# Subject-conditioned residual matmul: half of the residual folded into the weights as an identity, weight picking moved to VectorE, PSUM evacuation split between VectorE and ScalarE

A Trainium2 kernel in raw Bass, reviewed for correctness before it was run.

## The reference

~~~python
import numpy as np
import jax
import jax.numpy as jnp
def _softmax(x, axis=-1):
    return jax.nn.softmax(x, axis=axis)
def _gelu(x):
    return jax.nn.gelu(x, approximate=True)
def _silu(x):
    return jax.nn.silu(x)
def _sigmoid(x):
    return jax.nn.sigmoid(x)
def _layernorm(x, axis=-1, eps=1e-05):
    m = jnp.mean(x, axis=axis, keepdims=True)
    v = jnp.var(x, axis=axis, keepdims=True)
    return (x - m) / jnp.sqrt(v + eps)
def _scatter_add(tgt, idx, src, axis=0):
    return tgt.at[idx].add(src)
def _segment_sum(src, seg, n):
    return jax.ops.segment_sum(src, seg, n)
kernel_name = 'mk_cond_resid_d1_seqx_r2_f87d8e'
def setup_inputs(seed: int=0):
    np.random.seed(seed)
    _w = jnp.asarray
    def _rec_inputs():
        import jax
        import jax.numpy as jnp
        _rk = jax.random.key(seed)
        x = -7.109e-05 + 0.9999 * jax.random.normal(jax.random.fold_in(_rk, 1), (128, 128, 1024), jnp.float32)
        _lenS = 128 - jax.random.randint(jax.random.fold_in(_rk, 7), (128,), 0, max(1, 128 // 4) + 1, jnp.int32)
        _lenS2 = 128 - jax.random.randint(jax.random.fold_in(_rk, 8), (128,), 0, max(1, 128 // 4) + 1, jnp.int32)
        itok_B_0_7 = jax.random.randint(jax.random.fold_in(_rk, 11), (128,), 0, 8, jnp.int32)
        return (x, itok_B_0_7)
    x, itok_B_0_7 = _rec_inputs()
    def _L0_cond_setup():
        import jax, jax.numpy as jnp
        import numpy as np
        B, C, D, T, N_SUBJECTS = (128, 128, 128, 1024, 8)
        key = jax.random.key(seed)
        kx, ks, kw = jax.random.split(key, 3)
        x = jax.random.normal(kx, (B, C, T), dtype=jnp.float32)
        subjects = jax.random.randint(ks, (B,), 0, N_SUBJECTS, dtype=jnp.int64)
        weights = jax.random.normal(kw, (N_SUBJECTS, C, D), dtype=jnp.float32) * (1.0 / C ** 0.5)
        return {'x': x, 'subjects': subjects, 'weights': weights}
    _L0_cond_all = _L0_cond_setup()
    _L0_cond_in = {k: v for k, v in _L0_cond_all.items() if k in ('weights',)}
    del _L0_cond_all
    return {'x': x, 'itok_B_0_7': itok_B_0_7, 'L0_cond_weights': _L0_cond_in['weights']}
def reference(x, itok_B_0_7, L0_cond_weights):
    import jax
    import jax.numpy as jnp
    def _L0_cond_ref(x, subjects, weights):
        import jax, jax.numpy as jnp
        import numpy as np
        B, C, D, T, N_SUBJECTS = (128, 128, 128, 1024, 8)
        w = weights[subjects]
        out = jnp.einsum('bct,bcd->bdt', x, w)
        return out
    x = x + _L0_cond_ref(x, itok_B_0_7, L0_cond_weights)
    return x
_drawn_inputs = setup_inputs
def setup_inputs(seed=0):
    import zlib
    import numpy as np
    out = dict(_drawn_inputs(seed))
    spreads = {}
    factors = {}
    for name, (base, spread) in spreads.items():
        noise = np.random.default_rng([zlib.crc32(name.encode()), seed]).standard_normal(out[name].shape)
        drawn = base * np.exp(spread * noise) if base else spread * noise
        out[name] = jnp.asarray(drawn.astype(out[name].dtype))
    for name, factor in factors.items():
        out[name] = (out[name] * factor).astype(out[name].dtype)
    return out
~~~

## The kernel before

This version passed the check below.

~~~python
import numpy as np
import concourse.bass as bass
from concourse import mybir
from contextlib import ExitStack
PSUM_BANK_COLS = 512
DMA_INC = 16
SLOTS = 12
PICK_AHEAD = 4
PRODUCTS = 2
def subject_residual_kernel(nc, x, subjects, weights, out):
    f32, i32 = mybir.dt.float32, mybir.dt.int32
    B, C, T = x.shape
    S, _, D = weights.shape
    assert C == D == nc.NUM_PARTITIONS
    H, R = C // 2, 2
    TILES = B // 2
    LAPS, REST = divmod(TILES, SLOTS)
    assert LAPS and SLOTS % PRODUCTS == 0 and REST % PRODUCTS == 0 and REST == PICK_AHEAD
    BANKS = T // PSUM_BANK_COLS
    LOW, HIGH = slice(0, H), slice(H, C)
    add = mybir.AluOpType.add
    x_of_tile = x.rearrange("(n a) (h r) t -> n (a h) (r t)", a=2, r=R)
    out_of_tile = out.rearrange("(n a) (h r) t -> n (a h) (r t)", a=2, r=R)
    with ExitStack() as ctx:
        x_ring = ctx.enter_context(nc.sbuf_tensor("x_ring", [C, SLOTS, R, T], f32))
        weight_halves = ctx.enter_context(nc.sbuf_tensor("weight_halves", [C, S // 2, R, D], f32))
        weight_bank = ctx.enter_context(nc.sbuf_tensor("weight_bank", [C, S, R, D], f32))
        weight_ring = ctx.enter_context(nc.sbuf_tensor("weight_ring", [C, SLOTS, R, D], f32))
        crossed = ctx.enter_context(nc.sbuf_tensor("crossed", [C, 2, T], f32))
        subject_row = ctx.enter_context(nc.sbuf_tensor("subject_row", [1, B], i32))
        product = [[ctx.enter_context(nc.psum_tensor(f"product{i}_{a}", [D, T], f32)) for a in range(2)]
                   for i in range(PRODUCTS)]
        subjects_in = ctx.enter_context(nc.semaphore("subjects_in"))
        weights_in = ctx.enter_context(nc.semaphore("weights_in"))
        bank_low = ctx.enter_context(nc.semaphore("bank_low"))
        bank_high = ctx.enter_context(nc.semaphore("bank_high"))
        x_in = [ctx.enter_context(nc.semaphore(f"x_in{s}")) for s in range(SLOTS)]
        x_out = [ctx.enter_context(nc.semaphore(f"x_out{s}")) for s in range(SLOTS)]
        picked = ctx.enter_context(nc.semaphore("picked"))
        multiplied = ctx.enter_context(nc.semaphore("multiplied"))
        summed = ctx.enter_context(nc.semaphore("summed"))
        copied = ctx.enter_context(nc.semaphore("copied"))
        joined = ctx.enter_context(nc.semaphore("joined"))
        block = ctx.enter_context(nc.Block())
        @block.sync
        def _(sp):
            def load(tile, slot, stored):
                sp.wait_ge(x_out[slot], stored)
                sp.dma_start(x_ring[:, slot, :, :], x_of_tile[bass.ds(tile, 1)]).then_inc(x_in[slot], DMA_INC)
            sp.dma_start(weight_halves[:, :, :, :],
                         weights.rearrange("(i a) (h r) d -> (a h) i (r d)", a=2, r=R)).then_inc(weights_in, DMA_INC)
            for slot in range(SLOTS):
                sp.dma_start(x_ring[:, slot, :, :], x_of_tile[slot]).then_inc(x_in[slot], DMA_INC)
            with sp.Fori(1, LAPS) as lap:
                for slot in range(SLOTS):
                    load(lap * SLOTS + slot, slot, lap * DMA_INC)
            for slot in range(REST):
                load(LAPS * SLOTS + slot, slot, DMA_INC * LAPS)
        @block.vector
        def _(dve):
            def sums(tile, slot):
                low, high = product[slot % PRODUCTS]
                dve.wait_ge(multiplied, tile + 1)
                dve.tensor_tensor(x_ring[LOW, slot, 0, :], low[LOW, :], x_ring[LOW, slot, 0, :], add)
                dve.tensor_tensor(x_ring[HIGH, slot, 0, :], high[HIGH, :], x_ring[HIGH, slot, 0, :], add)
                dve.tensor_tensor(x_ring[LOW, slot, 1, :], low[HIGH, :], x_ring[LOW, slot, 1, :], add).then_inc(summed, 1)
            dve.sem_inc(summed, PRODUCTS)
            dve.wait_ge(weights_in, DMA_INC)
            for i in range(S // 2):
                for place, parity in ((0, 0), (1, 1)):
                    cols = slice(place * H, (place + 1) * H)
                    dve.tensor_copy(weight_bank[LOW, 2 * i, :, cols], weight_halves[LOW, i, :, parity::2])
                    last = dve.tensor_copy(weight_bank[LOW, 2 * i + 1, :, cols], weight_halves[HIGH, i, :, parity::2])
            last.then_inc(bank_low, 1)
            with dve.Fori(0, LAPS) as lap:
                for slot in range(SLOTS):
                    sums(lap * SLOTS + slot, slot)
            for slot in range(REST):
                sums(LAPS * SLOTS + slot, slot)
        @block.scalar
        def _(act):
            def cross(tile, slot):
                act.wait_ge(multiplied, tile + 1)
                act.copy(crossed[HIGH, slot % 2, :], product[slot % PRODUCTS][1][LOW, :]).then_inc(copied, 1)
            def store(tile, slot):
                act.wait_ge(summed, tile + (PRODUCTS + 1))
                act.wait_ge(joined, tile + 1)
                act.dma_start(out_of_tile[bass.ds(tile, 1)], x_ring[:, slot, :, :]).then_inc(x_out[slot], DMA_INC)
            def step(tile, slot):
                act.wait_ge(joined, tile - 1)
                cross(tile, slot)
                store(tile - 1, (slot - 1) % SLOTS)
            act.dma_start(subject_row[0:1, :], subjects.rearrange("(one b) -> one b", one=1)).then_inc(subjects_in, DMA_INC)
            act.sem_inc(copied, PRODUCTS)
            act.wait_ge(weights_in, DMA_INC)
            for i in range(S // 2):
                for place, parity in ((0, 1), (1, 0)):
                    cols = slice(place * H, (place + 1) * H)
                    act.copy(weight_bank[HIGH, 2 * i, :, cols], weight_halves[LOW, i, :, parity::2])
                    last = act.copy(weight_bank[HIGH, 2 * i + 1, :, cols], weight_halves[HIGH, i, :, parity::2])
            last.then_inc(bank_high, 1)
            cross(0, 0)
            cross(1, 1)
            store(0, 0)
            for slot in range(2, SLOTS):
                act.wait_ge(joined, slot - 1)
                cross(slot, slot)
                store(slot - 1, slot - 1)
            with act.Fori(1, LAPS) as lap:
                for slot in range(SLOTS):
                    step(lap * SLOTS + slot, slot)
            for slot in range(REST):
                step(LAPS * SLOTS + slot, slot)
            store(TILES - 1, REST - 1)
            for slot in range(SLOTS):
                act.wait_ge(x_out[slot], DMA_INC * (LAPS + (slot < REST)))
        @block.gpsimd
        def _(pool):
            def pick(tile, slot):
                for a, half in enumerate((LOW, HIGH)):
                    subject = pool.value_load(subject_row[0:1, bass.ds(tile * 2 + a, 1)], min_val=0, max_val=S - 1)
                    done = pool.tensor_copy(weight_ring[half, slot, :, :], weight_bank[half, bass.ds(subject, 1), :, :])
                done.then_inc(picked, 1)
            def join(tile, slot):
                pool.wait_ge(copied, tile + (PRODUCTS + 1))
                pool.tensor_tensor(x_ring[HIGH, slot, 1, :], crossed[HIGH, slot % 2, :], x_ring[HIGH, slot, 1, :],
                                   add).then_inc(joined, 1)
            pool.wait_ge(subjects_in, DMA_INC)
            pool.wait_ge(bank_low, 1)
            pool.wait_ge(bank_high, 1)
            for tile in range(PICK_AHEAD):
                pick(tile, tile)
            with pool.Fori(0, LAPS) as lap:
                for slot in range(SLOTS):
                    join(lap * SLOTS + slot, slot)
                    pick(lap * SLOTS + (slot + PICK_AHEAD), (slot + PICK_AHEAD) % SLOTS)
            for slot in range(REST):
                join(LAPS * SLOTS + slot, slot)
        @block.tensor
        def _(pe):
            def multiply(tile, slot, landed):
                pe.wait_ge(picked, tile + 1)
                pe.wait_ge(summed, tile + 1)
                pe.wait_ge(copied, tile + 1)
                pe.wait_ge(x_in[slot], landed)
                for n in range(BANKS):
                    cols = slice(n * PSUM_BANK_COLS, (n + 1) * PSUM_BANK_COLS)
                    for r in range(R):
                        for a, half in enumerate((LOW, HIGH)):
                            last = pe.matmul(product[slot % PRODUCTS][a][:, cols], weight_ring[half, slot, r, :],
                                             x_ring[half, slot, r, cols], start=r == 0, stop=r == R - 1,
                                             tile_position=(a * H, 0))
                last.then_inc(multiplied, 1)
            with pe.Fori(0, LAPS) as lap:
                for slot in range(SLOTS):
                    multiply(lap * SLOTS + slot, slot, lap * DMA_INC + DMA_INC)
            for slot in range(REST):
                multiply(LAPS * SLOTS + slot, slot, DMA_INC * (LAPS + 1))
def kernel(x, itok_B_0_7, L0_cond_weights):
    import concourse.bacc as bacc
    from concourse.bass_utils import run_bass_kernel_spmd
    nc = bacc.Bacc("TRN2", target_bir_lowering=False, num_devices=1)
    arrays = {"x": np.ascontiguousarray(x), "subjects": np.ascontiguousarray(itok_B_0_7),
              "weights": np.ascontiguousarray(L0_cond_weights)}
    given = [nc.dram_tensor(name, a.shape, mybir.dt.from_np(a.dtype), kind="ExternalInput").ap()
             for name, a in arrays.items()]
    out = nc.dram_tensor("out", arrays["x"].shape, mybir.dt.float32, kind="ExternalOutput").ap()
    subject_residual_kernel(nc, *given, out)
    return run_bass_kernel_spmd(nc, [arrays], core_ids=[0]).results[0]["out"]
~~~

## The change

The change removes the GpSimd join and the `crossed` buffer. An identity block is added to the prepared weights, so for half of the output rows the matmul itself yields x plus the product, and ScalarE only has to copy those rows out of PSUM. VectorE adds the residual for the other half and also takes over picking each tile's weights, four tiles ahead. Weight preparation shrinks to two strided copies per engine, and TensorE relies on `summed` rather than a per-tile wait on `picked`.

~~~diff
--- before.py
+++ after.py
@@ -14,34 +14,36 @@
     assert C == D == nc.NUM_PARTITIONS
     H, R = C // 2, 2
     TILES = B // 2
     LAPS, REST = divmod(TILES, SLOTS)
-    assert LAPS and SLOTS % PRODUCTS == 0 and REST % PRODUCTS == 0 and REST == PICK_AHEAD
+    assert LAPS and SLOTS % PRODUCTS == 0 and REST % PRODUCTS == 0 and REST == PICK_AHEAD > PRODUCTS
     BANKS = T // PSUM_BANK_COLS
     LOW, HIGH = slice(0, H), slice(H, C)
+    EVEN, ODD = slice(0, H), slice(H, D)
+    EVENS, ODDS = slice(0, S, 2), slice(1, S, 2)
     add = mybir.AluOpType.add
     x_of_tile = x.rearrange("(n a) (h r) t -> n (a h) (r t)", a=2, r=R)
     out_of_tile = out.rearrange("(n a) (h r) t -> n (a h) (r t)", a=2, r=R)
     with ExitStack() as ctx:
         x_ring = ctx.enter_context(nc.sbuf_tensor("x_ring", [C, SLOTS, R, T], f32))
         weight_halves = ctx.enter_context(nc.sbuf_tensor("weight_halves", [C, S // 2, R, D], f32))
         weight_bank = ctx.enter_context(nc.sbuf_tensor("weight_bank", [C, S, R, D], f32))
         weight_ring = ctx.enter_context(nc.sbuf_tensor("weight_ring", [C, SLOTS, R, D], f32))
-        crossed = ctx.enter_context(nc.sbuf_tensor("crossed", [C, 2, T], f32))
+        eye = ctx.enter_context(nc.sbuf_tensor("eye", [C, H], f32))
         subject_row = ctx.enter_context(nc.sbuf_tensor("subject_row", [1, B], i32))
         product = [[ctx.enter_context(nc.psum_tensor(f"product{i}_{a}", [D, T], f32)) for a in range(2)]
                    for i in range(PRODUCTS)]
         subjects_in = ctx.enter_context(nc.semaphore("subjects_in"))
         weights_in = ctx.enter_context(nc.semaphore("weights_in"))
-        bank_low = ctx.enter_context(nc.semaphore("bank_low"))
+        eye_low = ctx.enter_context(nc.semaphore("eye_low"))
+        eye_high = ctx.enter_context(nc.semaphore("eye_high"))
         bank_high = ctx.enter_context(nc.semaphore("bank_high"))
         x_in = [ctx.enter_context(nc.semaphore(f"x_in{s}")) for s in range(SLOTS)]
         x_out = [ctx.enter_context(nc.semaphore(f"x_out{s}")) for s in range(SLOTS)]
         picked = ctx.enter_context(nc.semaphore("picked"))
         multiplied = ctx.enter_context(nc.semaphore("multiplied"))
         summed = ctx.enter_context(nc.semaphore("summed"))
         copied = ctx.enter_context(nc.semaphore("copied"))
-        joined = ctx.enter_context(nc.semaphore("joined"))
         block = ctx.enter_context(nc.Block())
         @block.sync
         def _(sp):
             def load(tile, slot, stored):
@@ -55,92 +57,82 @@
                 for slot in range(SLOTS):
                     load(lap * SLOTS + slot, slot, lap * DMA_INC)
             for slot in range(REST):
                 load(LAPS * SLOTS + slot, slot, DMA_INC * LAPS)
+        @block.gpsimd
+        def _(pool):
+            pool.memset(eye[:, :], 0.0)
+            for begin, made in ((0, eye_low), (H, eye_high)):
+                half = slice(begin, begin + H)
+                pool.affine_select(eye[half, :], eye[half, :], pattern=[[-1, H]], base=0, channel_multiplier=1,
+                                   compare_op=mybir.AluOpType.not_equal, fill=1.0).then_inc(made, 1)
         @block.vector
         def _(dve):
+            def bank(half, source, subjects_of):
+                return dve.tensor_copy(
+                    weight_bank[half, subjects_of, :, :].rearrange("h i r (q k) -> h i r q k", q=2),
+                    weight_halves[source, :, :, :].rearrange("h i r (k q) -> h i r q k", q=2))
+            def add_eye(half, row, columns):
+                cells = weight_bank[half, :, row, columns]
+                return dve.tensor_tensor(cells, cells, eye[half, :].rearrange("h (s k) -> h s k", s=1).broadcast_to(
+                    (H, S, H)), add)
+            def pick(tile, slot):
+                for a, half in enumerate((LOW, HIGH)):
+                    subject = dve.value_load(subject_row[0:1, bass.ds(tile * 2 + a, 1)], min_val=0, max_val=S - 1)
+                    done = dve.tensor_copy(weight_ring[half, slot, :, :], weight_bank[half, bass.ds(subject, 1), :, :])
+                return done
             def sums(tile, slot):
                 low, high = product[slot % PRODUCTS]
                 dve.wait_ge(multiplied, tile + 1)
                 dve.tensor_tensor(x_ring[LOW, slot, 0, :], low[LOW, :], x_ring[LOW, slot, 0, :], add)
-                dve.tensor_tensor(x_ring[HIGH, slot, 0, :], high[HIGH, :], x_ring[HIGH, slot, 0, :], add)
-                dve.tensor_tensor(x_ring[LOW, slot, 1, :], low[HIGH, :], x_ring[LOW, slot, 1, :], add).then_inc(summed, 1)
+                dve.tensor_tensor(x_ring[HIGH, slot, 1, :], high[HIGH, :], x_ring[HIGH, slot, 1, :], add).then_inc(summed, 1)
             dve.sem_inc(summed, PRODUCTS)
             dve.wait_ge(weights_in, DMA_INC)
-            for i in range(S // 2):
-                for place, parity in ((0, 0), (1, 1)):
-                    cols = slice(place * H, (place + 1) * H)
-                    dve.tensor_copy(weight_bank[LOW, 2 * i, :, cols], weight_halves[LOW, i, :, parity::2])
-                    last = dve.tensor_copy(weight_bank[LOW, 2 * i + 1, :, cols], weight_halves[HIGH, i, :, parity::2])
-            last.then_inc(bank_low, 1)
+            bank(LOW, LOW, EVENS)
+            bank(LOW, HIGH, ODDS)
+            dve.wait_ge(eye_low, 1)
+            add_eye(LOW, 1, ODD)
+            dve.wait_ge(eye_high, 1)
+            dve.wait_ge(bank_high, 1)
+            add_eye(HIGH, 0, EVEN)
+            dve.wait_ge(subjects_in, DMA_INC)
+            for tile in range(PICK_AHEAD):
+                pick(tile, tile).then_inc(picked, 1)
             with dve.Fori(0, LAPS) as lap:
                 for slot in range(SLOTS):
                     sums(lap * SLOTS + slot, slot)
+                    pick(lap * SLOTS + (slot + PICK_AHEAD), (slot + PICK_AHEAD) % SLOTS)
             for slot in range(REST):
                 sums(LAPS * SLOTS + slot, slot)
         @block.scalar
         def _(act):
-            def cross(tile, slot):
+            def bank(half, source, subjects_of):
+                return act.copy(
+                    weight_bank[half, subjects_of, :, :].rearrange("h i r (q k) -> h i r q k", q=2),
+                    weight_halves[source, :, :, :].rearrange("h i r (k q) -> h i r q k", q=2))
+            def step(tile, slot):
+                low, high = product[slot % PRODUCTS]
                 act.wait_ge(multiplied, tile + 1)
-                act.copy(crossed[HIGH, slot % 2, :], product[slot % PRODUCTS][1][LOW, :]).then_inc(copied, 1)
-            def store(tile, slot):
+                act.copy(x_ring[LOW, slot, 1, :], low[HIGH, :])
+                act.copy(x_ring[HIGH, slot, 0, :], high[LOW, :]).then_inc(copied, 1)
+                act.wait_ge(copied, tile + (PRODUCTS + 1))
                 act.wait_ge(summed, tile + (PRODUCTS + 1))
-                act.wait_ge(joined, tile + 1)
                 act.dma_start(out_of_tile[bass.ds(tile, 1)], x_ring[:, slot, :, :]).then_inc(x_out[slot], DMA_INC)
-            def step(tile, slot):
-                act.wait_ge(joined, tile - 1)
-                cross(tile, slot)
-                store(tile - 1, (slot - 1) % SLOTS)
             act.dma_start(subject_row[0:1, :], subjects.rearrange("(one b) -> one b", one=1)).then_inc(subjects_in, DMA_INC)
             act.sem_inc(copied, PRODUCTS)
             act.wait_ge(weights_in, DMA_INC)
-            for i in range(S // 2):
-                for place, parity in ((0, 1), (1, 0)):
-                    cols = slice(place * H, (place + 1) * H)
-                    act.copy(weight_bank[HIGH, 2 * i, :, cols], weight_halves[LOW, i, :, parity::2])
-                    last = act.copy(weight_bank[HIGH, 2 * i + 1, :, cols], weight_halves[HIGH, i, :, parity::2])
-            last.then_inc(bank_high, 1)
-            cross(0, 0)
-            cross(1, 1)
-            store(0, 0)
-            for slot in range(2, SLOTS):
-                act.wait_ge(joined, slot - 1)
-                cross(slot, slot)
-                store(slot - 1, slot - 1)
-            with act.Fori(1, LAPS) as lap:
+            bank(HIGH, LOW, EVENS)
+            bank(HIGH, HIGH, ODDS).then_inc(bank_high, 1)
+            with act.Fori(0, LAPS) as lap:
                 for slot in range(SLOTS):
                     step(lap * SLOTS + slot, slot)
             for slot in range(REST):
                 step(LAPS * SLOTS + slot, slot)
-            store(TILES - 1, REST - 1)
             for slot in range(SLOTS):
                 act.wait_ge(x_out[slot], DMA_INC * (LAPS + (slot < REST)))
-        @block.gpsimd
-        def _(pool):
-            def pick(tile, slot):
-                for a, half in enumerate((LOW, HIGH)):
-                    subject = pool.value_load(subject_row[0:1, bass.ds(tile * 2 + a, 1)], min_val=0, max_val=S - 1)
-                    done = pool.tensor_copy(weight_ring[half, slot, :, :], weight_bank[half, bass.ds(subject, 1), :, :])
-                done.then_inc(picked, 1)
-            def join(tile, slot):
-                pool.wait_ge(copied, tile + (PRODUCTS + 1))
-                pool.tensor_tensor(x_ring[HIGH, slot, 1, :], crossed[HIGH, slot % 2, :], x_ring[HIGH, slot, 1, :],
-                                   add).then_inc(joined, 1)
-            pool.wait_ge(subjects_in, DMA_INC)
-            pool.wait_ge(bank_low, 1)
-            pool.wait_ge(bank_high, 1)
-            for tile in range(PICK_AHEAD):
-                pick(tile, tile)
-            with pool.Fori(0, LAPS) as lap:
-                for slot in range(SLOTS):
-                    join(lap * SLOTS + slot, slot)
-                    pick(lap * SLOTS + (slot + PICK_AHEAD), (slot + PICK_AHEAD) % SLOTS)
-            for slot in range(REST):
-                join(LAPS * SLOTS + slot, slot)
         @block.tensor
         def _(pe):
             def multiply(tile, slot, landed):
-                pe.wait_ge(picked, tile + 1)
                 pe.wait_ge(summed, tile + 1)
                 pe.wait_ge(copied, tile + 1)
                 pe.wait_ge(x_in[slot], landed)
                 for n in range(BANKS):
@@ -150,8 +142,9 @@
                             last = pe.matmul(product[slot % PRODUCTS][a][:, cols], weight_ring[half, slot, r, :],
                                              x_ring[half, slot, r, cols], start=r == 0, stop=r == R - 1,
                                              tile_position=(a * H, 0))
                 last.then_inc(multiplied, 1)
+            pe.wait_ge(picked, PICK_AHEAD)
             with pe.Fori(0, LAPS) as lap:
                 for slot in range(SLOTS):
                     multiply(lap * SLOTS + slot, slot, lap * DMA_INC + DMA_INC)
             for slot in range(REST):
~~~

## The check

The check is the build for the chip, then a run in the instruction-level simulator with its race detector on. The run must end, and the outputs must be finite and agree with the reference within bounds. The ways it can end:

A. it passes
B. a data race: two accesses to the same memory (SBUF, PSUM or DRAM) that nothing orders, a PSUM bank conflict among them
C. a semaphore race: a wait that different increments can meet, or an increment or clear that is not ordered with a wait and can change what the wait sees
D. deadlock or hang: instructions wait on each other for ever, whether the build finds the cycle, the simulator stops, or the run times out
E. NaN or inf turns up in an output or on the way
F. wrong values: finite, but they differ from the reference by more than the check allows
G. a read of memory that was never written or still holds another tile's data, or an access out of bounds
H. the build refuses the kernel: no space, an operand or instruction that the hardware rules do not allow, or a check of the builder such as low-precision accumulation
I. the chip stops the program with an error

## The review, before the run

**Same-engine chains in the setup (least trusted).** VectorE writes `weight_bank[LOW]` in two `bank` copies. `add_eye(LOW, 1, ODD)` then reads and rewrites it, and `pick` reads it again. The waits between are on `eye_low`, `eye_high`, `bank_high` and `subjects_in`, so none covers VectorE's own writes.
- The Trainium skill's "VectorE: DVE Perf Modes" says that program order alone does not make such a read safe.
- The same page says an instruction whose input quadrant differs from the last one read starts only after all earlier Vector work has finished.
- `bank(LOW, HIGH, ODDS)` reads from quadrant 2, `add_eye(LOW…)` from 0, `add_eye(HIGH…)` from 2, and `pick` from 0 then 2. Every link is therefore held on the chip.
- A detector that demands a semaphore for any same-engine read-after-write would still object.
- On GpSimd, `memset` then `affine_select` touch the same partitions, so the same core does both in order.

**Picked weights.** `pe.wait_ge(picked, PICK_AHEAD)` covers tiles 0 to 3. For tile t ≥ 4, `pe.wait_ge(summed, tile + 1)` with the initial 2 means sums(t-2) has completed. pick(t) is issued right after sums(t-4), so it precedes that increment in VectorE order. The last pick is 4*12+11+4 = 63, so all 64 tiles are picked. pick(t+4) overwrites the ring slot of tile t-8, whose matmuls ended before `multiplied` reached t+1. Safe.

**PSUM.** Four [128, 1024] fp32 tensors fill the 8 banks. VectorE reads `low[LOW]` and `high[HIGH]`; ScalarE reads `low[HIGH]` and `high[LOW]`. They share banks but not quadrants. The passing version already had unordered reads of `high[HIGH]` and `high[LOW]`. TensorE reuses a product pair only after `summed` and `copied` report tile t-2. The two row tiles write different banks. Safe.

**x_ring.** ScalarE writes `[LOW, slot, 1]` and `[HIGH, slot, 0]`; VectorE writes `[LOW, slot, 0]` and `[HIGH, slot, 1]`. Both wait for `multiplied`, so TensorE has finished reading. The store waits for `copied` ≥ t+3, ScalarE's own completion, and `summed` ≥ t+3. Reloads wait on `x_out[slot]`. Safe.

**Counts and deadlock.** `copied` and `summed` each run from 2 to 66, and `multiplied` reaches 64. Final `x_out` waits are 96 for slots 0 to 3 and 80 for the rest. VectorE's setup waits point only to GpSimd, ScalarE and DMAs, and none points back. No cycle.

**Values.** Both bank halves now hold even d in columns 0 to 63 and odd d in 64 to 127. For `LOW`, row 1, `ODD`: channel 2h+1 is added to output 2h+1, copied to `[LOW, slot, 1]`. For `HIGH`, row 0, `EVEN`: 2h to 2h, copied to `[HIGH, slot, 0]`. VectorE adds x for the remaining two blocks, so each output gets x exactly once. This needs `affine_select` to count channels from the operand's first partition; an absolute count would leave the high identity zero. Folding 1 into fp32 weights costs about one rounding.

**Initialisation.** `eye` is fully set by the memset. `weight_bank` is fully covered by EVENS and ODDS on both halves.

**Operand shapes.** The `bank` copies carry four free dimensions, `i r q k`, on VectorE and ScalarE. "SBUF — State Buffer" describes a 4-D tensor layout, which fits. A narrower form for ScalarE would require merging: the source folds (i r) to three dimensions and the destination folds (r q k) to two. `add_eye` needs only two free dimensions, with a zero step for the broadcast. Its two SBUF inputs start in the same quadrant.

The remaining doubts are how strictly same-engine order is judged and how the build treats the wide patterns. Everything else is closed by a wait.

Chances: A 0.53, B 0.25, C 0.01, D 0.02, E 0.01, F 0.05, G 0.01, H 0.11, I 0.01.

Forecast: A

## The result

The version failed with a data race.

~~~text
RaceCondition: Single-core race (core 0)
READ(eye) without proper synchronization with prior op WRITE(eye) which is Pool instruction #5, but this READ is only synchronized with Pool instructions through #4.
Prior Instruction I-180 :  PL Memset out=[dt.float32@eye_set:[[64, 128], [1, 64]]] mode=Const constant=0 
Current Instruction I-181 :  PL TensorScalarAffineSelect out=[dt.float32@eye_set:[[64, 64], [1, 64]]] in=[R[Pool_val_1065353216_182], dt.float32@eye_set:[[64, 64], [1, 64]]] base=0 pattern=[[-1, 64]] channel_multiplier=1 compare_op=AluOpType.not_equal fill_value=nan  update:S[eye_low]++1
~~~

## The repair

A later version passed the same check. Against the failing version:

~~~diff
--- before.py
+++ after.py
@@ -34,8 +34,11 @@
                    for i in range(PRODUCTS)]
         subjects_in = ctx.enter_context(nc.semaphore("subjects_in"))
         weights_in = ctx.enter_context(nc.semaphore("weights_in"))
+        eye_zero = ctx.enter_context(nc.semaphore("eye_zero"))
         eye_low = ctx.enter_context(nc.semaphore("eye_low"))
         eye_high = ctx.enter_context(nc.semaphore("eye_high"))
+        bank_low = ctx.enter_context(nc.semaphore("bank_low"))
+        eyes_added = ctx.enter_context(nc.semaphore("eyes_added"))
         bank_high = ctx.enter_context(nc.semaphore("bank_high"))
         x_in = [ctx.enter_context(nc.semaphore(f"x_in{s}")) for s in range(SLOTS)]
         x_out = [ctx.enter_context(nc.semaphore(f"x_out{s}")) for s in range(SLOTS)]
@@ -60,7 +63,8 @@
                 load(LAPS * SLOTS + slot, slot, DMA_INC * LAPS)
         @block.gpsimd
         def _(pool):
-            pool.memset(eye[:, :], 0.0)
+            pool.memset(eye[:, :], 0.0).then_inc(eye_zero, 1)
+            pool.wait_ge(eye_zero, 1)
             for begin, made in ((0, eye_low), (H, eye_high)):
                 half = slice(begin, begin + H)
                 pool.affine_select(eye[half, :], eye[half, :], pattern=[[-1, H]], base=0, channel_multiplier=1,
@@ -88,12 +92,14 @@
             dve.sem_inc(summed, PRODUCTS)
             dve.wait_ge(weights_in, DMA_INC)
             bank(LOW, LOW, EVENS)
-            bank(LOW, HIGH, ODDS)
+            bank(LOW, HIGH, ODDS).then_inc(bank_low, 1)
             dve.wait_ge(eye_low, 1)
+            dve.wait_ge(bank_low, 1)
             add_eye(LOW, 1, ODD)
             dve.wait_ge(eye_high, 1)
             dve.wait_ge(bank_high, 1)
-            add_eye(HIGH, 0, EVEN)
+            add_eye(HIGH, 0, EVEN).then_inc(eyes_added, 1)
+            dve.wait_ge(eyes_added, 1)
             dve.wait_ge(subjects_in, DMA_INC)
             for tile in range(PICK_AHEAD):
                 pick(tile, tile).then_inc(picked, 1)
~~~

## Which parts matter

Each of these was run through the same check:

- only the part of the repair at lines 37 to 39 (from `eye_low = ctx.enter_context(nc.semaphore("eye_low"))`) of the failing version: failed with a data race, as before
- the repair without its part at lines 63 to 63 (from `pool.memset(eye[:, :], 0.0)`) of the failing version: failed with a data race, as before
- the repair without its part at lines 91 to 93 (from `bank(LOW, HIGH, ODDS)`) of the failing version: failed with a data race ("RaceCondition: Single-core race (core 0) / READ(weight_bank) without proper synchronization with prior op WRITE(weight_bank) which is DVE instruction #1, but this READ is only synchronized with DVE instructions through #0. / Prior Instruction I-192 : DVE TensorCopy wait:S[weights_in]>=16 out=[dt.float32@weight_bank_set:[[2048, 64], [512, 4], [1, 256]]] in=[dt.float32@weight_halves_set:[[1024, 64], [128, 8], [1, 2], [2, 64]]] ")
- the repair without its part at lines 96 to 96 (from `add_eye(HIGH, 0, EVEN)`) of the failing version: failed with a data race ("RaceCondition: Single-core race (core 0) / READ(weight_bank) without proper synchronization with prior op WRITE(weight_bank) which is DVE instruction #3, but this READ is only synchronized with DVE instructions through #2. / Prior Instruction I-196 : DVE TensorTensor wait:S[bank_low]>=1 out=[dt.float32@weight_bank_set+192:[[2048, 64], [256, 8], [1, 64]]] in=[dt.float32@weight_bank_set+192:[[2048, 64], [256, 8], [1, 64]], dt.float32@eye_set:[[64, 64], [0, 8], [1, 64]]] op=AluOpType.add ")

## Why

**The fault.** The failing version makes engines read SBUF bytes that they have just written themselves, with no semaphore between the two instructions. The first such pair that the tool meets is on GpSimd:

`pool.memset(eye[:, :], 0.0)`

followed by `pool.affine_select(eye[half, :], eye[half, :], ...)`.

The memset carries no `then_inc`, and GpSimd executes no wait before the select. The select reads `eye` as its input, which is a read after write on one engine. The detector does not count program order as synchronisation here.

That is what the message says. The prior operation is `PL Memset` over all 128 partitions, "Pool instruction #5". The reader is "only synchronized with Pool instructions through #4". The current instruction is the first of the two selects: it covers 64 partitions from the start of `eye` and updates `S[eye_low]`. The increments on `eye_low` and `eye_high` come after the reads, so they order VectorE behind GpSimd but not GpSimd behind itself.

**Two more races of the same kind.** VectorE has the pattern twice in its setup, and the partial runs show both.
- `bank(LOW, LOW, EVENS)` and `bank(LOW, HIGH, ODDS)` write `weight_bank[LOW]`, and `add_eye(LOW, 1, ODD)` reads it for all S subjects. Without the `bank_low` part the tool names I-192, DVE instruction #1. Its output starts at offset 0 with a step of 512 over four entries, so it is the EVENS copy.
- `add_eye` writes `weight_bank`, and `pick` reads it. Without the `eyes_added` part the tool names I-196, DVE instruction #3. Its output starts at offset 192, which is row 1 (128) plus column 64, so it is `add_eye(LOW, 1, ODD)`. The existing waits on `eye_low`, `eye_high`, `bank_high` and `subjects_in` say nothing of VectorE's own writes.

**The repair.** Each pair gets an increment on the producer and a wait on the same engine before the consumer: `eye_zero`, `bank_low` and `eyes_added`. Each semaphore gets one increment and one wait for 1.

In this check, one increment on the later producer covers the earlier one. With `bank_low` in place, the next message reads "only synchronized with DVE instructions through #2", so both copies were covered by the increment on the second. In the same way `eyes_added` on `add_eye(HIGH, 0, EVEN)` covers the low add before it.

The waits are a real cure, because the consumer now starts after the producer's completion increment. The runs show that all three pairs are needed. The declarations alone left the first race as it was. Nothing else in the change was altered, so the PSUM sharing, the `x_ring` ordering, the four-dimension copies and the identity placement pass as written.

**Not settled.** The printed messages of the two VectorE runs stop before the current instruction, so `add_eye` and `pick` as the readers follow from the code. Which earlier Pool instructions make up #0 to #4 is not shown. Whether the failing version computes the right values when its order is not checked is not run.

## On a chip

Nothing shown ran on a chip. The Trainium skill's "GPSIMD Engine Reference" reports stale reads where a different core wrote the partitions in the preceding Pool instruction; in the reported pair, the memset and the first select, each core reads its own partitions, and the page does not say whether that is safe before the write has landed. For the VectorE pairs, the held-instruction rule that the review cites would make each reader wait because the start quadrants alternate, but that rule is described as a model, so harm on the chip is possible and not established.

## The review in hindsight

The review came close. It marked the setup chains as least trusted and wrote that "A detector that demands a semaphore for any same-engine read-after-write would still object." That is the cause of both VectorE races, yet it gave B 0.25 and forecast A.

The step that went wrong for the reported race is "On GpSimd, `memset` then `affine_select` touch the same partitions, so the same core does both in order." This argues about the chip's cores, while the check judges whether a semaphore orders the two accesses. For VectorE, "Every link is therefore held on the chip." follows the page's model, and the sentence on the detector qualified it; the forecast gave that qualification too little weight.

The diff gave a sign before any run. In the version that passed, no engine reads SBUF bytes that it last wrote itself: `weight_bank` is written by VectorE and ScalarE and read by GpSimd behind `bank_low` and `bank_high`. The change deletes `bank_low` in the very step that moves `pick` onto VectorE. The earlier pass was therefore no evidence that the detector accepts program order for an SBUF read after write on one engine. The new code even waits on ScalarE's own completions, with `act.wait_ge(copied, tile + (PRODUCTS + 1))`, before the store.

## What to carry to other kernels

When work moves onto the engine that produces its input, the old cross-engine semaphore tends to go with the move; list every SBUF read after write that now sits on one engine and find a completion wait for each. Setup code such as a memset followed by an in-place select counts as much as the loop. A wait on another engine's semaphore does not by itself cover the engine's own earlier writes, and an argument that the hardware happens to order them does not satisfy a check that asks for a semaphore. One increment on the last of several VectorE producers was enough to cover the earlier ones in this check.
